# A change to a kernel

A Trainium2 kernel in raw Bass. Each change is traced through the code before it is run; then its result is given, and at the end why.

## The inputs

The reference program's inputs, by name, type and shape:

~~~text
L0_attn_x: float32 [8, 2048, 512]
L0_attn_Wq: float32 [512, 512]
L0_attn_Wk: float32 [512, 512]
L0_attn_Wv: float32 [512, 512]
L0_attn_Wo: float32 [512, 512]
L0_attn_Wg: float32 [512, 512]
L0_attn_Wb: float32 [512, 16]
L0_attn_cq_w: float32 [512, 4]
L0_attn_cq_b: float32 [512]
L0_attn_ck_w: float32 [512, 4]
L0_attn_ck_b: float32 [512]
L0_attn_cv_w: float32 [512, 4]
L0_attn_cv_b: float32 [512]
L0_attn_nw: float32 [32]
L0_ffn_weight: float32 [512, 512]
L0_ffn_bias: float32 [512]
~~~

## The kernel

This version passes the check below. Parts that the changes do not touch are left out, as marked.

~~~python
from contextlib import ExitStack
import concourse.bass as bass
from concourse import mybir
F32 = mybir.dt.float32
U32 = mybir.dt.uint32
ALU = mybir.AluOpType
ACT = mybir.ActivationFunctionType
AX_X = mybir.AxisListType.X
P = 128
D = 512
C = 32
H4 = P // C
Q4 = D // P
G = 256
NC = G // C
NT = G // P
TAPS = 4
BATCH = 8
# ... lines 19 to 27 left out
    def __init__(self, sem, per, first_group=0):
        self.sem, self.per = sem, per
        self.credit = (SLACK + first_group) * per
    def after(self, group, n):
        k, c = group
        return k * (2 * self.per) + ((c + SLACK) * self.per + n)
def back(group, n):
    return (group[0], group[1] - n)
def parity(group):
    return group[1] % 2
def index(group):
    return group[0] * 2 + group[1]
def build(nc, x, Wq, Wk, Wv, Wo, Wg, Wb, cq_w, cq_b, ck_w, ck_b, cv_w, cv_b, nw, Wf, bias, out):
    groups = x.shape[0] * x.shape[1] // G
    with ExitStack() as ctx:
        def sb(name, shape, dt=F32):
            return ctx.enter_context(nc.sbuf_tensor(name, [P] + shape, dt))
        signals = []
        def signal(name, per, first_group=0):
            s = Signal(ctx.enter_context(nc.semaphore(name)), per, first_group)
            signals.append(s)
            return s
        def sem(name):
            return ctx.enter_context(nc.semaphore(name))
# ... lines 52 to 54 left out
        w_b = sb("w_b", [Q4, P])
# ... lines 56 to 63 left out
        x_in = sb("x_in", [NT, D])
# ... lines 65 to 68 left out
        beta = sb("beta", [Q4, NC])
        raw = [sb(f"raw{p}", [2, TAPS - 1 + G]) for p in range(2)]
        acc = [sb(f"acc{p}", [2, G]) for p in range(2)]
        hist = sb("hist", [BATCH, 3, Q4, TAPS - 1])
        kq = [sb(f"kq{p}", [2, Q4, G]) for p in range(2)]
# ... lines 74 to 80 left out
        neg_b = [sb(f"neg_b{p}", [Q4, NC]) for p in range(2)]
# ... lines 82 to 84 left out
        p_t = [sb(f"p_t{p}", [Q4, NC, C]) for p in range(2)]
        k_tok = [sb(f"k_tok{p}", [Q4, NC, C]) for p in range(2)]
        v_tok = sb("v_tok", [Q4, NC, C])
        a_v = [sb(f"a_v{p}", [Q4, NC, C]) for p in range(2)]
        inv = sb("inv", [C, C])
        outer = sb("outer", [16 * 16])
        inv_t = sb("inv_t", [Q4 * NC, C])
        state_all = sb("state_all", [BATCH, Q4, C])
        state = [sb(f"state{p}", [Q4, C]) for p in range(2)]
# ... lines 94 to 96 left out
        gate = [sb(f"gate{p}", [Q4, G]) for p in range(2)]
        o_tok = [sb(f"o_tok{p}", [NC, Q4, C]) for p in range(2)]
# ... lines 99 to 103 left out
        x_res = sb("x_res", [NT, D])
        y_sb = sb("y_sb", [NT, D])
        x_1 = [sb(f"x_1{p}", [NT, D]) for p in range(2)]
        z_q = sb("z_q", [NT, D])
# ... lines 108 to 114 left out
        f_sb = sb("f_sb", [NT, D])
        norms = ["ln1", "lny", "ln2", "lnf"]
        bn = {n: sb("bn_" + n, [NT, 6]) for n in norms}
        mv = {n: sb("mv_" + n, [NT, 2]) for n in norms}
        ve = {n: sb("ve_" + n, [NT]) for n in norms}
        rstd = {n: sb("rstd_" + n, [NT]) for n in norms}
        shift = {n: sb("shift_" + n, [NT]) for n in norms}
        bank = [ctx.enter_context(nc.psum_tensor(f"bank{b}", [P, D], F32)) for b in range(BANKS)]
        chain_ps = ctx.enter_context(nc.psum_tensor("chain_ps", [P, D], F32))
        o_ps = [ctx.enter_context(nc.psum_tensor(f"o_ps{p}", [P, D], F32)) for p in range(2)]
        x_loaded = signal("x_loaded", 16)
        res_loaded = signal("res_loaded", 16)
        stored = signal("stored", 16)
        norm_made = {n: signal("norm_" + n, 4, f) for n, f in zip(norms, (0, -2, -2, -3))}
        rstd_made = {n: signal("rstd_" + n, 4, f) for n, f in zip(norms, (0, -2, -2, -3))}
        normed = {n: signal("normed_" + n, 2, f) for n, f in zip(norms, (0, -2, -2, -3))}
        xt_full = signal("xt_full", 2)
        beta_full = signal("beta_full", 1)
        proj_full = signal("proj_full", 6)
        gram_full = signal("gram_full", 4)
        gate_full = signal("gate_full", 2)
        z_full = signal("z_full", NC, -1)
        u_full = signal("u_full", NC, -1)
        s_full = signal("s_full", NC, -1)
        o_full = signal("o_full", NC, -1)
# ... lines 140 to 151 left out
        y_made = signal("y_made", 2, -2)
# ... lines 153 to 155 left out
        scales_made = signal("scales_made", 8)
        gram_made = signal("gram_made", 8)
        ktok_made = signal("ktok_made", 1)
        vtok_made = signal("vtok_made", 1)
# ... lines 160 to 167 stand in the diff
        o_stat = signal("o_stat", 3, -2)
        quant_made = signal("quant_made", 10, -3)
        f_made = signal("f_made", 2, -3)
        kscale_made = signal("kscale_made", 3)
# ... lines 172 to 174 left out
        x1_made = signal("x1_made", 2, -2)
        out_made = signal("out_made", 2, -3)
        held = sem("held")
        weights_in = sem("weights_in")
        init_pool = sem("init_pool")
        init_dve = sem("init_dve")
        wq_chain = sem("wq_chain")
# ... lines 182 to 194 stand in the diff
        emptied = {"beta": (tanh_made, 0, 1)}
        for n in range(2):
            emptied[f"x{n}"] = (xt_made, 0, n + 1)
            emptied[f"d{n}"] = (dt_made, 3, n + 1)
            emptied[f"f{n}"] = (f_made, 3, n + 1)
            emptied[f"y{n}"] = (y_made, 2, n + 1)
# ... lines 201 to 205 left out
        stage_of = {"x": "front", "b": "front", "k": "front", "q": "front", "v": "front",
                    "d": "last", "f": "last", "y": "tail", "g": "front"}
        def stage(name):
            return "front" if name.startswith("gram") else stage_of[name[0]]
        def bank_before(name, body, stages_by_body):
            n = order.index(name)
# ... lines 212 to 218 left out
        ALL = ("front", "back", "tail", "last")
        END = [("back", "tail", "last"), ("tail", "last"), ("last",)]
# ... lines 221 to 231 left out
        def rows(view, group):
            g = index(group)
            n = g % BATCH * steps_t + g // BATCH
            return view[n] if isinstance(n, int) else view[bass.ds(n, 1)].rearrange("o p s d -> (o p) s d")
        def slot(group):
            g = index(group) + BATCH
            n = g % BATCH
            return bass.ds(n, 1)
# ... lines 240 to 243 left out
        def _(sp):
# ... lines 245 to 247 left out
            sp.dma_start(x_in[:], rows(x_g, (0, 0))).then_inc(x_loaded.sem, 16)
            for name, w in zip("qkvg", (Wq, Wk, Wv, Wg)):
# ... lines 250 to 258 left out
            sp.dma_start(bias_row[:], bias.rearrange("(o n) -> o n", o=1).broadcast_to([P, D])).then_inc(weights_in, 16)
# ... lines 260 to 263 left out
            def load_next(i):
                sp.wait_ge(normed["ln1"].sem, normed["ln1"].after(i, 2))
                sp.dma_start(x_in[:], rows(x_g, (i[0], i[1] + 1))).then_inc(x_loaded.sem, 16)
            def load_residual(g):
                sp.wait_ge(x1_made.sem, x1_made.after(back(g, 1), 2))
                sp.dma_start(x_res[:], rows(x_g, g)).then_inc(res_loaded.sem, 16)
            def store(g):
                sp.wait_ge(out_made.sem, out_made.after(g, 2))
                sp.dma_start(rows(out_g, g), f_sb[:]).then_inc(stored.sem, 16)
# ... lines 273 to 291 left out
        def _(pe):
# ... lines 293 to 308 left out
            def turn_x(g, n, body, by_body):
                b = open_bank(f"x{n}", body, by_body)
                pe.wait_ge(normed["ln1"].sem, normed["ln1"].after(g, n + 1))
# ... lines 312 to 314 left out
            def project_beta(g, body, by_body):
                b = open_bank("beta", body, by_body)
                pe.wait_ge(xt_made.sem, xt_made.after(g, 2))
                for kc in range(Q4):
                    last = pe.matmul(b[:, 0:G], w_b[:, kc], x_t[:, kc], start=(kc == 0), stop=(kc == Q4 - 1))
# ... lines 320 to 332 left out
            def gram(q, g, body, by_body):
# ... lines 334 to 336 left out
                for c in range(NC):
                    for h in range(H4):
                        r = slice(C * h, C * h + C)
                        last = pe.matmul(b[r, c], kq[parity(g)][r, 0, q, C * c:C * c + C],
                                         kq[parity(g)][r, :, q, C * c:C * c + C], start=True, stop=True)
                last.then_inc(gram_full.sem, 1)
            def tiles(dst, lhs, rhs_of, first=None, stop=True):
                for q in range(Q4):
                    for h in range(H4):
                        r = slice(C * h, C * h + C)
                        start = True if first is None else (first and q == 0)
                        last = pe.matmul(dst[r, C * q:C * q + C], lhs(r, q), rhs_of(r, q), start=start, stop=stop,
                                         skip_group_check=first is not None)
                return last
            def read_state(g, c):
                if c == 0:
                    pe.wait_ge(state_got.sem, state_got.after(g, 1))
                else:
                    pe.wait_ge(state_made.sem, state_made.after(g, c))
                pe.sem_inc(held, 1)
                key, st = kq[parity(g)], state[c % 2]
                tiles(chain_ps, lambda r, q: key[r, 0, q, C * c:C * c + C], lambda r, q: st[r, q]).then_inc(z_full.sem, 1)
                pe.wait_ge(o_made.sem, o_made.after(g, c - 1))
                pe.sem_inc(held, 1)
                tiles(o_ps[c % 2], lambda r, q: key[r, 1, q, C * c:C * c + C], lambda r, q: st[r, q], first=True, stop=False)
            def solve(g, c):
# ... lines 363 to 366 left out
                tiles(chain_ps, lambda r, q: inv_t[r, q * NC + c], lambda r, q: rhs[r, q]).then_inc(u_full.sem, 1)
            def update(g, c):
                pe.wait_ge(u_made.sem, u_made.after(g, c + 1))
                pe.sem_inc(held, 1)
                p = parity(g)
                tiles(chain_ps, lambda r, q: k_tok[p][r, q, c], lambda r, q: u_sb[r, q]).then_inc(s_full.sem, 1)
                tiles(o_ps[c % 2], lambda r, q: p_t[p][r, q, c], lambda r, q: u_sb[r, q], first=False).then_inc(o_full.sem, 1)
# ... lines 374 to 397 left out
            def body(i, stages, by_body):
                g0, g1, g2, g3 = (back(i, n) for n in range(4))
                for c in range(NC):
                    for n, step in enumerate((read_state, solve, update)):
                        if "back" in stages:
                            step(g1, c)
                        for item in plan[3 * c + n].split():
# ... lines 405 to 408 left out
                            if name == "beta":
# ... lines 410 to 414 left out
                            elif name[0] == "d":
                                turn_d(g3, int(name[1]), i, by_body)
                            elif name[0] == "f":
                                linear(g3, int(name[1]), kcs, i, by_body)
                            elif name[0] == "y":
                                project_out(g2, int(name[1]), kcs, i, by_body)
# ... lines 421 to 425 left out
        def _(act):
# ... lines 427 to 440 left out
            def beta_half_tanh(g):
                act.wait_ge(beta_full.sem, beta_full.after(g, 1))
                act.wait_ge(scales_made.sem, scales_made.after(back(g, 1), 1))
                act.activation(beta_tanh[:], bank[bank_no["beta"]][:, 0:G], ACT.Tanh, scale=0.5).then_inc(tanh_made.sem, 1)
# ... lines 445 to 449 left out
            def first_tap(g, item):
                t, half = item // 2, item % 2
                name = "kqv"[t] + str(half)
                b = bank[bank_no[name]][:].rearrange("p (m t) -> p m t", m=2)
                act.wait_ge(proj_full.sem, proj_full.after(g, item + 1))
                act.wait_ge(conv_made.sem, conv_made.after(g, 6 * (item - 1)))
                act.activation(raw[item % 2][:, :, TAPS - 1:TAPS - 1 + G], b, ACT.Copy).then_inc(raw_made.sem, 1)
                act.wait_ge(silu_made.sem, silu_made.after(g, item - 1))
                for m in range(2):
                    ch = 2 * half + m
                    act.activation(acc[item % 2][:, m], b[:, m], ACT.Identity, scale=conv_w[:, t, ch, TAPS - 1:TAPS],
                                   bias=conv_b[:, t, ch:ch + 1]).then_inc(tap_made.sem, 1)
            def silu(g, item):
                t, half = item // 2, item % 2
                act.wait_ge(conv_made.sem, conv_made.after(g, 6 * (item + 1)))
                if item == 0:
                    act.wait_ge(o_full.sem, o_full.after(back(g, 2), NC))
                if item == 4:
                    act.wait_ge(vtok_made.sem, vtok_made.after(back(g, 1), 1))
                dst = v_ch[:, 2 * half:2 * half + 2] if t == 2 else kq[parity(g)][:, t, 2 * half:2 * half + 2]
                act.activation(dst, acc[item % 2][:], ACT.Silu).then_inc(silu_made.sem, 1)
            def square_of(g, t):
                act.wait_ge(silu_made.sem, silu_made.after(g, 2 * t + 2))
                if t == 0:
                    act.wait_ge(o_stat.sem, o_stat.after(back(g, 2), 1))
                else:
                    act.wait_ge(scales_made.sem, scales_made.after(g, 3))
                act.activation(square[:].rearrange("p q c t -> p q (c t)"), kq[parity(g)][:, t], ACT.Square).then_inc(square_made.sem, 1)
            def gate_silu(g, half):
                act.wait_ge(gated.sem, gated.after(back(g, 2), 1))
                act.wait_ge(gate_full.sem, gate_full.after(g, half + 1))
                act.activation(gate[parity(g)][:, 2 * half:2 * half + 2],
                               bank[bank_no[f"g{half}"]][:].rearrange("p (m t) -> p m t", m=2), ACT.Silu).then_inc(gate_made.sem, 1)
            def move_o(g, c):
                if c == 0:
                    act.wait_ge(o_norm.sem, o_norm.after(back(g, 2), 2))
                act.wait_ge(o_full.sem, o_full.after(g, c + 1))
                act.activation(o_tok[parity(g)][:, c], o_ps[c % 2][:, 0:P].rearrange("p (q v) -> p q v", q=Q4), ACT.Copy).then_inc(o_made.sem, 1)
            def square_o(g):
                act.wait_ge(o_made.sem, o_made.after(g, NC))
                act.wait_ge(scales_made.sem, scales_made.after(last_front(back(g, -1)), 7))
                act.activation(square[:].rearrange("p a b v -> p (a b v)"),
                               o_tok[parity(g)][:].rearrange("p c q v -> p (c q v)"), ACT.Square).then_inc(osq_made.sem, 1)
            def move_y(g, n):
                act.wait_ge(x1_made.sem, x1_made.after(back(g, 1), n + 1))
                act.wait_ge(y_full.sem, y_full.after(g, n + 1))
                act.activation(y_sb[:, n], bank[bank_no[f"y{n}"]][:], ACT.Copy).then_inc(y_made.sem, 1)
            def norm_rows(name, g, dst, src):
                act.wait_ge(rstd_made[name].sem, rstd_made[name].after(g, 4))
                for n in range(NT):
                    act.activation(dst[:, n], src[:, n], ACT.Identity, scale=rstd[name][:, n:n + 1],
                                   bias=shift[name][:, n:n + 1]).then_inc(normed[name].sem, 1)
            def norm_x(g):
                act.wait_ge(xt_full.sem, xt_full.after(back(g, 1), 2))
                norm_rows("ln1", g, x_n, x_in)
            def norm_x1(g):
                act.wait_ge(quant_made.sem, quant_made.after(back(g, 1), 10))
                norm_rows("ln2", g, z_q, x_1[parity(g)])
            norm_x((0, 0))
            def body(i, stages, by_body):
                g0, g1, g2, g3 = (back(i, n) for n in range(4))
                front, rec, tail, end = (s in stages for s in ALL)
                if front:
                    move_x(g0, 0)
                    move_x(g0, 1)
                if tail:
# ... lines 516 to 526 stand in the diff
                if front:
                    first_tap(g0, 2)
                    silu(g0, 1)
                    square_of(g0, 0)
                    first_tap(g0, 3)
                    silu(g0, 2)
                if end:
                    move_d(g3, 0)
                    move_d(g3, 1)
                if rec:
# ... lines 537 to 567 stand in the diff
                    gate_silu(g0, 1)
                if end:
                    norm_rows("lnf", g3, f_sb, f_sb)
                if rec:
                    move_o(g1, 7)
# ... lines 573 to 579 stand in the diff
            dve.memset(q_term[1][:], 1.0)
            dve.drain().then_inc(init_dve, 1)
            dve.wait_ge(init_dve, 1)
            dve.wait_ge(weights_in, 16 * n_weight_dmas)
            wb_in = x_t[:].rearrange("p a b -> p (a b)")[:, 0:Q4 * 16].rearrange("p (c q h) -> p c h q", c=Q4, q=Q4)
            wb_out = w_b[:].rearrange("p c (h r) -> p c h r", h=H4)
# ... lines 586 to 591 stand in the diff
                blocks = "p s (b e) -> p (s b) e"
                flat = "p s b -> p (s b)"
                t, st = z_q[:].rearrange("p s n -> p (s n)"), step_q[:].rearrange("p s n -> p (s n)")
                steps = (
                    lambda: dve.tensor_reduce(amax[:].rearrange(flat), src[:].rearrange(blocks, e=C), AX_X, ALU.max,
                                              apply_absolute_value=True),
                    lambda: dve.tensor_scalar(scale_q[:], amax[:], 1.0 / FP6_MAX, EPS_MX, ALU.mult, ALU.max),
                    lambda: dve.reciprocal(inv_scale[:], scale_q[:]),
                    lambda: dve.tensor_tensor(z_q[:].rearrange(blocks, e=C), src[:].rearrange(blocks, e=C),
                                              per_block(inv_scale[:].rearrange(flat)), ALU.mult),
                    lambda: dve.tensor_scalar(st.bitcast(U32), t.bitcast(U32), 0x7F800000, None, ALU.bitwise_and),
                    lambda: dve.tensor_scalar(st, st, 1.0, None, ALU.max),
                    lambda: dve.scalar_tensor_tensor(t, st, -2.0 ** -23, t, ALU.mult, ALU.add),
                    lambda: dve.scalar_tensor_tensor(t, st, ROUND, t, ALU.mult, ALU.add),
                    lambda: dve.scalar_tensor_tensor(t, st, -ROUND, t, ALU.mult, ALU.add),
                    lambda: dve.tensor_tensor(x_d[:].rearrange(blocks, e=C), z_q[:].rearrange(blocks, e=C),
                                              per_block(scale_q[:].rearrange(flat)), ALU.mult),
# ... lines 609 to 616 left out
            dve.drain().then_inc(prepared, 1)
            def norm_stats(name, g, n, src, ready):
                s = norm_made[name]
                dve.wait_ge(*ready)
# ... lines 621 to 631 stand in the diff
                ms = slice(2 * half, 2 * half + 2)
                kept = hist[:, slot(g), t, ms]
# ... lines 634 to 639 stand in the diff
                dve.wait_ge(tap_made.sem, tap_made.after(g, 2 * item + 2))
                for j in range(TAPS - 1):
                    for m in range(2):
                        if j:
# ... lines 644 to 649 stand in the diff
                dve.transpose(beta_tok[:].rearrange("p c q -> p (c q)"), beta_tanh[:]).then_inc(s.sem, 1)
                dve.wait_ge(s.sem, s.after(g, 1))
                dve.wait_ge(kscale_made.sem, kscale_made.after(back(g, 1), 2))
                dve.tensor_scalar(beta[:].rearrange("p q c -> p c q"), beta_tok[:, :, 0:Q4], 0.5, 0.5,
                                  ALU.mult, ALU.add).then_inc(s.sem, 1)
            def key_scales(g):
                s = scales_made
                dve.wait_ge(square_made.sem, square_made.after(g, 1))
                dve.tensor_reduce(ssk[:].rearrange("p q c -> p (q c)"), square[:].rearrange("p q c t -> p (q c) t"), AX_X,
                                  ALU.add, apply_transpose=True).then_inc(s.sem, 1)
                dve.wait_ge(s.sem, s.after(g, 3))
                dve.tensor_scalar(ssk_eps[:], ssk[:], EPS_L2, None, ALU.add).then_inc(s.sem, 1)
# ... lines 662 to 664 left out
                dve.scalar_tensor_tensor(neg_b[parity(g)][:], beta[:], -1.0, rk2[:], ALU.mult, ALU.mult).then_inc(s.sem, 1)
            def query_term(g):
                s = scales_made
                dve.wait_ge(square_made.sem, square_made.after(g, 2))
                dve.tensor_reduce(ssq[:].rearrange("p q c -> p (q c)"), square[:].rearrange("p q c t -> p (q c) t"), AX_X,
                                  ALU.add, apply_transpose=True).then_inc(s.sem, 1)
                dve.wait_ge(s.sem, s.after(g, 7))
                dve.tensor_scalar(q_term[parity(g)][:].rearrange("p c q -> p q c"), ssq[:], EPS_RMS * C,
                                  EPS_RMS * C * EPS_L2, ALU.mult, ALU.add).then_inc(s.sem, 1)
            def take_gram(g, q):
# ... lines 675 to 677 left out
                dve.wait_ge(inv_begun.sem, inv_begun.after(back(g, 1), 1))
                dve.tensor_tensor(neg_b_gram[:, NC * q:NC * q + NC], b[:, :, 0], per_block(neg_b[parity(g)][:, q]),
                                  ALU.mult).then_inc(gram_made.sem, 1)
                dve.wait_ge(o_full.sem, o_full.after(back(g, 2), NC))
                dve.tensor_tensor(p_t[parity(g)][:, q], b[:, :, 1], mask_incl[:, None, :].broadcast_to([P, NC, C]),
                                  ALU.mult).then_inc(gram_made.sem, 1)
            def turn_keys(g):
                dve.wait_ge(silu_made.sem, silu_made.after(g, 2))
                dve.wait_ge(s_full.sem, s_full.after(back(g, 2), NC))
                dve.transpose(k_tok[parity(g)][:].rearrange("p q c t -> p (q c t)"),
                              kq[parity(g)][:, 0].rearrange("p q t -> p (q t)")).then_inc(ktok_made.sem, 1)
# ... lines 689 to 692 left out
                dve.transpose(v_tok[:].rearrange("p q c t -> p (q c t)"),
                              v_ch[:].rearrange("p q t -> p (q t)")).then_inc(vtok_made.sem, 1)
            def begin_inverse(g):
                dve.wait_ge(gram_masked.sem, gram_masked.after(g, Q4))
# ... lines 697 to 724 stand in the diff
                dve.wait_ge(s.sem, s.after(g, 2 * c))
                dve.tensor_tensor(z_scaled[:], chain_ps[:, 0:P].rearrange("p (q v) -> p q v", q=Q4), per_block(neg_b[p][:, :, c]),
                                  ALU.mult).then_inc(s.sem, 1)
                if c == 0:
# ... lines 729 to 731 left out
                dve.tensor_tensor(rhs[:], a_v[p][:, :, c], z_scaled[:], ALU.add).then_inc(s.sem, 1)
            def make_u(g, c):
                dve.wait_ge(u_full.sem, u_full.after(g, c + 1))
                dve.tensor_tensor(u_sb[:], chain_ps[:, 0:P].rearrange("p (q v) -> p q v", q=Q4), rhs[:], ALU.add)\
                   .then_inc(u_made.sem, 1)
            def make_state(g, c):
                if c == 0:
                    dve.wait_ge(state_got.sem, state_got.after(g, 1))
# ... lines 740 to 746 stand in the diff
                dve.wait_ge(osq_made.sem, osq_made.after(g, 1))
                dve.tensor_reduce(o_mean[:].rearrange("p c q -> p (c q)"), square[:].rearrange("p a b v -> p (a b) v"),
                                  AX_X, ALU.add).then_inc(s.sem, 1)
                dve.wait_ge(s.sem, s.after(g, 1))
                dve.wait_ge(o_norm.sem, o_norm.after(back(g, 1), 1))
                dve.scalar_tensor_tensor(o_var[:], o_mean[:], 1.0 / C, q_term[parity(g)][:], ALU.mult, ALU.add)\
                   .then_inc(s.sem, 1)
            def turn_o(g):
                s = o_stat
                dve.wait_ge(o_norm.sem, o_norm.after(g, 2))
# ... lines 757 to 766 stand in the diff
                for n in part:
                    if n == 4:
                        dve.wait_ge(gated.sem, gated.after(g, 1))
                    if n == 0:
                        dve.wait_ge(normed["ln2"].sem, normed["ln2"].after(g, 2))
                    else:
                        dve.wait_ge(s.sem, s.after(g, n))
                    if n == 9:
                        dve.wait_ge(dt_full.sem, dt_full.after(back(g, 1), 2))
                    steps[n]().then_inc(s.sem, 1)
            def add_bias(g, n):
# ... lines 778 to 840 stand in the diff
        @block.gpsimd
        def _(pool):
            for t, value in ((ident, 0.0), (mask_incl, 1.0), (minus_half, -0.5)):
                pool.memset(t[:], value).then_inc(init_pool, 1)
# ... lines 845 to 848 left out
            for mask, base, sign in ((mask_incl, 0, 1), (mask_rows, -1, -1)):
                for h in range(H4):
                    r = slice(C * h, C * h + C)
                    pool.wait_ge(init_pool, 5 + h + (H4 if mask is mask_rows else 0))
# ... lines 853 to 856 left out
            def make_rstd(name, g):
                s = rstd_made[name]
                pool.wait_ge(norm_made[name].sem, norm_made[name].after(g, 4))
                pool.sem_inc(held, 1)
                pool.tensor_scalar(ve[name][:], mv[name][:, :, 1], EPS_LN, None, ALU.add).then_inc(s.sem, 1)
                pool.wait_ge(s.sem, s.after(g, 1))
                pool.wait_ge(normed[name].sem, normed[name].after(back(g, 1), 2))
                pool.tensor_tensor(rstd[name][:], ve[name][:], minus_half[:, 0:NT], ALU.pow).then_inc(s.sem, 1)
                pool.wait_ge(s.sem, s.after(g, 2))
                pool.tensor_tensor(shift[name][:], mv[name][:, :, 0], rstd[name][:], ALU.mult).then_inc(s.sem, 1)
                pool.wait_ge(s.sem, s.after(g, 3))
                pool.sem_inc(held, 1)
                pool.tensor_scalar(shift[name][:], shift[name][:], -1.0, None, ALU.mult).then_inc(s.sem, 1)
            def key_norms(g):
# ... lines 871 to 875 left out
                pool.tensor_tensor(a_scale[:], beta[:], rk[:], ALU.mult).then_inc(s.sem, 1)
            def blocks_times(dst, src, scale):
                return pool.tensor_tensor(dst.rearrange("p a b e -> p (a b) e"), src.rearrange("p a b e -> p (a b) e"),
                                          scale.rearrange("p a b -> p (a b)")[:, :, None].broadcast_to([P, Q4 * NC, C]), ALU.mult)
            def scale_values(g):
# ... lines 881 to 884 left out
                blocks_times(a_v[parity(g)][:], v_tok[:], a_scale[:]).then_inc(s.sem, 1)
            def mask_gram(g, q):
                pool.wait_ge(gram_made.sem, gram_made.after(g, 2 * q + 1))
                m = neg_b_gram[:, NC * q:NC * q + NC]
                pool.tensor_tensor(m, m, mask_rows[:, None, :].broadcast_to([P, NC, C]), ALU.mult).then_inc(gram_masked.sem, 1)
            def scale_o(g):
# ... lines 891 to 897 left out
                blocks_times(o_scaled, o_tok[parity(g)][:], o_rstd[:]).then_inc(s.sem, 1)
            def gate_o(g):
# ... lines 900 to 902 left out
                pool.tensor_tensor(o_gated[:], o_ch.rearrange("p q c t -> p q (c t)"), gate[parity(g)][:], ALU.mult)\
                    .then_inc(gated.sem, 1)
            def add_residual(g):
                pool.wait_ge(res_loaded.sem, res_loaded.after(g, 16))
                pool.wait_ge(out_made.sem, out_made.after(back(g, 2), 2))
                for n in range(NT):
                    pool.wait_ge(normed["lny"].sem, normed["lny"].after(g, n + 1))
                    pool.tensor_tensor(x_1[parity(g)][:, n], y_sb[:, n], x_res[:, n], ALU.add).then_inc(x1_made.sem, 1)
            def add_x1(g):
                for n in range(NT):
                    pool.wait_ge(normed["lnf"].sem, normed["lnf"].after(g, n + 1))
                    pool.tensor_tensor(f_sb[:, n], f_sb[:, n], x_1[parity(g)][:, n], ALU.add).then_inc(out_made.sem, 1)
            make_rstd("ln1", (0, 0))
            def body(i, stages, by_body):
                g0, g1, g2, g3 = (back(i, n) for n in range(4))
                front, rec, tail, end = (s in stages for s in ALL)
                if tail:
                    scale_o(g2)
                    gate_o(g2)
                if front:
                    mask_gram(g0, 0)
                    mask_gram(g0, 1)
                    mask_gram(g0, 2)
                    mask_gram(g0, 3)
                    make_rstd("ln1", back(g0, -1))
                    key_norms(g0)
                if tail:
                    make_rstd("lny", g2)
                    add_residual(g2)
                if front:
                    scale_values(g0)
                if tail:
                    make_rstd("ln2", g2)
                if end:
                    make_rstd("lnf", g3)
                    add_x1(g3)
            bodies(pool, body)
_INS = ['L0_attn_x', 'L0_attn_Wq', 'L0_attn_Wk', 'L0_attn_Wv', 'L0_attn_Wo', 'L0_attn_Wg', 'L0_attn_Wb', 'L0_attn_cq_w',
        'L0_attn_cq_b', 'L0_attn_ck_w', 'L0_attn_ck_b', 'L0_attn_cv_w', 'L0_attn_cv_b', 'L0_attn_nw', 'L0_ffn_weight',
        'L0_ffn_bias']
def kernel(**inputs):
    import numpy as _np
    import concourse.bacc as _bacc
    from concourse import mybir as _mybir
    from concourse.bass_utils import run_bass_kernel_spmd as _run
# ... lines 948 to 958 left out
~~~

## The check

Each version is built for the chip and then run in the instruction-level simulator with its race detector on. The run must end, and the outputs must be finite and agree with the reference within bounds. A version can fail by a data race, a semaphore race, a deadlock, NaN or inf, wrong values, a read of memory that it has not written, or a refusal by the build. The simulator fills memory that was never written with NaN and refuses most reads of bytes that still belong to an earlier tile.

## Change 1, to the kernel above

~~~diff
--- before.py
+++ after.py
@@ -160,8 +160,7 @@
         inv_begun = signal("inv_begun", 1)
         inv_step = signal("inv_step", 2 * (C - 2))
         invt_made = signal("invt_made", 1)
-        state_got = signal("state_got", 1, -1)
-        state_put = signal("state_put", 1, -1)
+        state_got = signal("state_got", 1)
         rhs_made = signal("rhs_made", 2 * NC, -1)
         u_made = signal("u_made", NC, -1)
         state_made = signal("state_made", NC, -1)
@@ -182,13 +181,13 @@
         wt_full = sem("wt_full")
         wt_moved = sem("wt_moved")
         prepared = sem("prepared")
-        plan = ("x0 x1", "k0.0", "k0.1 beta",
-                "k1.0 k1.1", "q0.0", "q0.1 q1.0",
-                "q1.1", "d0 d1 v0.0", "gram0",
-                "gram1", "gram2", "gram3",
-                "v0.1", "y0.0 y0.1", "y1.0",
-                "y1.1 v1.0", "v1.1", "f0.0 f0.1",
-                "f1.0", "f1.1", "g0.0 g0.1",
+        plan = ("x0 x1", "k0.0", "k0.1",
+                "k1.0 k1.1", "q0.0 beta", "q0.1 q1.0",
+                "q1.1", "d0 d1 v0.0", "gram0 v0.1",
+                "gram1 y0.0", "gram2 y0.1", "gram3 y1.0",
+                "y1.1", "v1.0", "v1.1",
+                "f0.0", "f0.1", "f1.0",
+                "f1.1", "g0.0", "g0.1",
                 "g1.0", "g1.1", "")
         order = list(dict.fromkeys(item.split(".")[0] for slot_items in plan for item in slot_items.split()))
         bank_no = {name: n % BANKS for n, name in enumerate(order)}
@@ -516,11 +515,11 @@
                     square_o(g2)
                 if front:
                     first_tap(g0, 0)
-                    beta_half_tanh(g0)
                 if rec:
                     move_o(g1, 0)
                 if front:
                     first_tap(g0, 1)
+                    beta_half_tanh(g0)
                     silu(g0, 0)
                 if rec:
                     move_o(g1, 1)
@@ -537,31 +536,30 @@
                     move_o(g1, 2)
                 if front:
                     silu(g0, 3)
+                    first_tap(g0, 4)
                     square_of(g0, 1)
-                if rec:
-                    move_o(g1, 3)
-                if front:
-                    first_tap(g0, 4)
                 if tail:
                     move_y(g2, 0)
                 if rec:
-                    move_o(g1, 4)
+                    move_o(g1, 3)
                 if tail:
                     move_y(g2, 1)
                 if front:
+                    norm_x(back(g0, -1))
+                if rec:
+                    move_o(g1, 4)
+                if front:
                     first_tap(g0, 5)
                     silu(g0, 4)
-                    norm_x(back(g0, -1))
                 if tail:
                     norm_rows("lny", g2, y_sb, y_sb)
                 if rec:
                     move_o(g1, 5)
                 if front:
                     silu(g0, 5)
+                    gate_silu(g0, 0)
                 if rec:
                     move_o(g1, 6)
-                if front:
-                    gate_silu(g0, 0)
                 if tail:
                     norm_x1(g2)
                 if front:
@@ -573,7 +571,7 @@
             bodies(act, body)
         @block.vector
         def _(dve):
-            for t in (inv_t, k_tok[1], p_t[1], kq[1], a_v[1], neg_b[1], state_all, hist, o_tok[0], o_tok[1], gate[0], gate[1],
+            for t in (inv_t, k_tok[1], p_t[1], kq[1], a_v[1], neg_b[1], state_all, state[0], hist, o_tok[0], o_tok[1], gate[0], gate[1],
                       x_res, x_1[0], x_1[1], z_q, w_b):
                 dve.memset(t[:], 0.0)
             dve.memset(q_term[0][:], 1.0)
@@ -586,6 +584,10 @@
             for kc in range(Q4):
                 dve.tensor_copy(wb_out[:, kc, :, 0:Q4], wb_in[:, kc])
             dve.tensor_scalar(w_o[:], w_o[:], nw_col[:], None, ALU.mult)
+            def weave(*parts):
+                parts = list(parts)
+                while parts:
+                    parts = [p for p in parts if next(p, parts) is not parts]
             def per_block(view):
                 return view[:, :, None].broadcast_to([P, view.shape[1], C])
             def quantise(src):
@@ -621,11 +623,12 @@
                 if n == 0:
                     dve.wait_ge(rstd_made[name].sem, rstd_made[name].after(back(g, 1), 4))
                 dve.bn_stats(bn[name][:, n], src[:, n]).then_inc(s.sem, 1)
+                yield
                 dve.wait_ge(s.sem, s.after(g, 2 * n + 1))
                 dve.sem_inc(held, 1)
                 dve.bn_aggr(mv[name][:, n], bn[name][:, n]).then_inc(s.sem, 1)
             def norm_x_stats(g, n):
-                norm_stats("ln1", g, n, x_in, (x_loaded.sem, x_loaded.after(g, 16)))
+                return norm_stats("ln1", g, n, x_in, (x_loaded.sem, x_loaded.after(g, 16)))
             def convolve(g, item):
                 t, half = item // 2, item % 2
                 r, a = raw[item % 2], acc[item % 2]
@@ -634,6 +637,7 @@
                 kept = kept.rearrange("p o m j -> p (o m) j")
                 dve.wait_ge(conv_made.sem, conv_made.after(g, 6 * (item - 1)))
                 dve.tensor_scalar(r[:, :, 0:TAPS - 1], kept, 1.0, None, ALU.mult).then_inc(hist_moved.sem, 1)
+                yield
                 dve.wait_ge(raw_made.sem, raw_made.after(g, item + 1))
                 dve.wait_ge(hist_moved.sem, hist_moved.after(g, 2 * item + 1))
                 dve.tensor_scalar(kept, r[:, :, G:G + TAPS - 1], 1.0, None, ALU.mult).then_inc(hist_moved.sem, 1)
@@ -644,6 +648,7 @@
                             dve.wait_ge(conv_made.sem, conv_made.after(g, 6 * item + 2 * (j - 1) + m + 1))
                         dve.scalar_tensor_tensor(a[:, m], r[:, m, j:j + G], conv_w[:, t, 2 * half + m, j:j + 1], a[:, m],
                                                  ALU.mult, ALU.add).then_inc(conv_made.sem, 1)
+                        yield
             def make_beta(g):
                 s = scales_made
                 dve.wait_ge(tanh_made.sem, tanh_made.after(g, 1))
@@ -697,28 +702,31 @@
                 dve.wait_ge(invt_made.sem, invt_made.after(back(g, 1), 1))
                 dve.transpose(inv[:].rearrange("p i j -> p j i"),
                               neg_b_gram[:].rearrange("p u j -> p j u")).then_inc(inv_begun.sem, 1)
-            def eliminate(g, j):
-                n = C - 1 - j
+            def eliminate(g, js):
                 s = inv_step
-                o = outer[:, 0:n * j].rearrange("p (i c) -> p i c", c=j)
-                if j == 1:
-                    dve.wait_ge(inv_begun.sem, inv_begun.after(g, 1))
-                else:
-                    dve.wait_ge(s.sem, s.after(g, 2 * j - 2))
-                dve.tensor_tensor(o, inv[:, j + 1:, j:j + 1].broadcast_to([P, n, j]),
-                                  inv[:, j:j + 1, 0:j].broadcast_to([P, n, j]), ALU.mult).then_inc(s.sem, 1)
-                dve.wait_ge(s.sem, s.after(g, 2 * j - 1))
-                dve.tensor_tensor(inv[:, j + 1:, 0:j], inv[:, j + 1:, 0:j], o, ALU.add).then_inc(s.sem, 1)
+                for j in js:
+                    n = C - 1 - j
+                    o = outer[:, 0:n * j].rearrange("p (i c) -> p i c", c=j)
+                    if j == 1:
+                        dve.wait_ge(inv_begun.sem, inv_begun.after(g, 1))
+                    else:
+                        dve.wait_ge(s.sem, s.after(g, 2 * j - 2))
+                    dve.tensor_tensor(o, inv[:, j + 1:, j:j + 1].broadcast_to([P, n, j]),
+                                      inv[:, j:j + 1, 0:j].broadcast_to([P, n, j]), ALU.mult).then_inc(s.sem, 1)
+                    yield
+                    dve.wait_ge(s.sem, s.after(g, 2 * j - 1))
+                    dve.tensor_tensor(inv[:, j + 1:, 0:j], inv[:, j + 1:, 0:j], o, ALU.add).then_inc(s.sem, 1)
+                    yield
             def turn_inverse(g):
                 dve.wait_ge(inv_step.sem, inv_step.after(g, 2 * (C - 2)))
                 dve.wait_ge(u_full.sem, u_full.after(back(g, 1), NC))
                 dve.transpose(inv_t[:].rearrange("p u i -> p i u"), inv[:]).then_inc(invt_made.sem, 1)
+            def kept_state(g):
+                return state_all[:, slot(g)].rearrange("p o q v -> p (o q) v")
             def get_state(g):
-                dve.wait_ge(state_put.sem, state_put.after(back(g, 1), 1))
-                dve.tensor_scalar(state[0][:], state_all[:, slot(g)].rearrange("p o q v -> p (o q) v"), 1.0, None, ALU.mult).then_inc(state_got.sem, 1)
-            def put_state(g):
-                dve.wait_ge(state_made.sem, state_made.after(g, NC))
-                dve.tensor_scalar(state_all[:, slot(g)].rearrange("p o q v -> p (o q) v"), state[0][:], 1.0, None, ALU.mult).then_inc(state_put.sem, 1)
+                dve.wait_ge(state_made.sem, state_made.after(back(g, 1), NC - 1))
+                dve.wait_ge(o_full.sem, o_full.after(back(g, 1), NC - 1))
+                dve.tensor_scalar(state[0][:], kept_state(g), 1.0, None, ALU.mult).then_inc(state_got.sem, 1)
             def make_rhs(g, c):
                 p, s = parity(g), rhs_made
                 dve.wait_ge(z_full.sem, z_full.after(g, c + 1))
@@ -740,7 +748,8 @@
                 else:
                     dve.wait_ge(state_made.sem, state_made.after(g, c))
                 dve.wait_ge(s_full.sem, s_full.after(g, c + 1))
-                dve.tensor_tensor(state[(c + 1) % 2][:], chain_ps[:, 0:P].rearrange("p (q v) -> p q v", q=Q4), state[c % 2][:],
+                new = state[(c + 1) % 2][:] if c < NC - 1 else kept_state(g)
+                dve.tensor_tensor(new, chain_ps[:, 0:P].rearrange("p (q v) -> p q v", q=Q4), state[c % 2][:],
                                   ALU.add).then_inc(state_made.sem, 1)
             def o_variance(g):
                 s = o_stat
@@ -757,10 +766,10 @@
                 dve.wait_ge(quant_made.sem, quant_made.after(back(g, 1), 9))
                 dve.transpose(o_ch.rearrange("p q c t -> p c q t"), o_scaled).then_inc(s.sem, 1)
             def norm_y_stats(g, n):
-                norm_stats("lny", g, n, y_sb, (y_made.sem, y_made.after(g, n + 1)))
+                return norm_stats("lny", g, n, y_sb, (y_made.sem, y_made.after(g, n + 1)))
             def norm_x1_stats(g):
                 for n in range(NT):
-                    norm_stats("ln2", g, n, x_1[parity(g)], (x1_made.sem, x1_made.after(g, n + 1)))
+                    yield from norm_stats("ln2", g, n, x_1[parity(g)], (x1_made.sem, x1_made.after(g, n + 1)))
             def quantise_part(g, part):
                 s = quant_made
                 steps = quantise(z_q)
@@ -778,63 +787,68 @@
                 dve.wait_ge(stored.sem, stored.after(back(g, 1), 16))
                 dve.wait_ge(f_full.sem, f_full.after(g, n + 1))
                 dve.tensor_tensor(f_sb[:, n], bank[bank_no[f"f{n}"]][:], bias_row[:], ALU.add).then_inc(f_made.sem, 1)
-                norm_stats("lnf", g, n, f_sb, (f_made.sem, f_made.after(g, n + 1)))
+                yield from norm_stats("lnf", g, n, f_sb, (f_made.sem, f_made.after(g, n + 1)))
             for n in range(NT):
-                norm_x_stats((0, 0), n)
+                weave(norm_x_stats((0, 0), n))
             def body(i, stages, by_body):
                 g0, g1, g2, g3 = (back(i, n) for n in range(4))
                 front, rec, tail, end = (s in stages for s in ALL)
-                def front_part(n):
-                    if n in (3, 5, 6, 8, 14, 17):
-                        convolve(g0, (3, 5, 6, 8, 14, 17).index(n))
+                def front_part(n, *beside):
+                    if n in (4, 5, 6, 8):
+                        beside += (convolve(g0, (4, 5, 6, 8).index(n)),)
+                    if n in (14, 17):
+                        beside += (convolve(g0, 4 + (n - 14) // 3),)
+                    if n in (7, 13):
+                        beside += (norm_x_stats(back(g0, -1), (n - 7) // 6),)
+                    if n == 13:
+                        begin_inverse(g0)
+                    if n >= 13:
+                        js = (1, 4, 7, 11, 14, 16, 19, 21, 23, 26, C - 1, C - 1)[n - 13:n - 11]
+                        beside += (eliminate(g0, range(*js)),)
+                    weave(*beside)
                     if n == 4:
                         make_beta(g0)
-                    if n in (7, 12):
-                        norm_x_stats(back(g0, -1), (n - 7) // 5)
                     if n == 9:
                         key_scales(g0)
                     if 9 <= n < 13:
                         take_gram(g0, n - 9)
                     if n == 10:
                         turn_keys(g0)
-                    if n == 12:
+                    if n == 11:
                         query_term(g0)
-                    if n == 13:
-                        begin_inverse(g0)
                     if n == 19:
                         turn_values(g0)
-                    eliminated = (1, 4, 8, 10, 13, 15, 17, 19, 21, 24, 28, C - 1)
-                    if n > 12:
-                        for j in range(eliminated[n - 13], eliminated[n - 12]):
-                            eliminate(g0, j)
+                    if n == 22:
+                        get_state(g0)
                 def tail_part(n):
-                    if n == 4:
+                    if n == 1:
                         o_variance(g2)
                     if n == 7:
                         turn_o(g2)
-                    if n in (15, 17):
-                        norm_y_stats(g2, (n - 15) // 2)
+                    if n in (15, 16):
+                        return (norm_y_stats(g2, n - 15),)
                     if n == 20:
-                        norm_x1_stats(g2)
+                        return (norm_x1_stats(g2),)
+                    return ()
                 def last_part(n):
-                    if n in (0, 1, 2, 4):
-                        quantise_part(g3, {0: range(0, 4), 1: range(4, 7), 2: range(7, 9), 4: range(9, 10)}[n])
+                    if n in (0, 1, 2, 3, 5):
+                        quantise_part(g3, {0: range(0, 3), 1: range(3, 4), 2: range(4, 7), 3: range(7, 9), 5: range(9, 10)}[n])
                     if n in (18, 21):
-                        add_bias(g3, (n - 18) // 3)
-                if rec:
-                    get_state(g1)
+                        return (add_bias(g3, (n - 18) // 3),)
+                    return ()
                 for c in range(NC):
                     for n, step in enumerate((make_rhs, make_u, make_state)):
                         if rec:
                             step(g1, c)
+                        beside = ()
                         if end:
-                            last_part(3 * c + n)
+                            beside += last_part(3 * c + n)
                         if tail:
-                            tail_part(3 * c + n)
+                            beside += tail_part(3 * c + n)
                         if front:
-                            front_part(3 * c + n)
-                if rec:
-                    put_state(g1)
+                            front_part(3 * c + n, *beside)
+                        else:
+                            weave(*beside)
                 if front:
                     turn_inverse(g0)
             bodies(dve, body)
~~~

### Trace

1. Hunks in diff order.
- Signals: `state_got` gets first group 0 in place of -1, and `state_put` goes.
- Plan: beta, v0.1, y0, y1, v1, f and g change slots, so the order of names and the bank map change.
- ACT body: `beta_half_tanh`, `first_tap(4)`, `move_y`, `norm_x` and `gate_silu(0)` move against the `move_o` calls.
- DVE memsets: `state[0]` is added.
- `weave` is new. `norm_stats`, `convolve`, `eliminate`, `norm_x1_stats` and `add_bias` become generators.
- `put_state` goes. `get_state` moves to the front part at n=22, and `make_state` for c=7 writes `kept_state(g)`.
- DVE body: `o_variance`, `query_term`, the quantise parts, the norm statistics and the elimination ranges move.

2. Does `weave` run every generator to its end? `next(p, parts) is not parts` yields None while the generator lives and returns the list once it ends, so it is dropped only then. `norm_x_stats` and `norm_y_stats` return generators. `last_part` and `tail_part` return tuples on every path. No call of a generator function is left undriven.

3. Elimination ranges: `(1, 4, 7, 11, 14, 16, 19, 21, 23, 26, 31, 31)[n-13:n-11]` gives (1,4) at n=13, (14,16) at n=17, (26,31) at n=22 and (31,31), empty, at n=23. So j runs 1..30, which is 60 increments and equals `2 * (C - 2)`. The outer product of j waits 2j-2, so the add that read `outer` has finished. The largest `n * j` is 240, inside 256.

4. Convolve items: n=4,5,6,8 give 0..3, and 14 and 17 give 4 and 5. Quantise parts 0..2, 3, 4..6, 7..8, 9 cover all ten. `turn_o` at n=7 waits `quant_made` 9, reached at n=3. `o_variance` at n=1 waits `osq_made`, which ACT makes near its body's start. Its read of `q_term` comes ahead of the write at n=11, with `turn_o`'s wait on `o_norm` in between.

5. Banks. With eight banks less `chain_ps` and two `o_ps`, five rotate (the `BANKS` line is left out). The order is x0 x1 k0 k1 q0 | beta q1 d0 d1 v0 | gram0 gram1 y0 gram2 gram3 | y1 v1 f0 f1 g0 | g1. The new tight one is gram3 after v0: PE slot 11 needs both taps of item 4. ACT makes them after `silu(3)` (DVE n=8) and v0.1 (PE slot 8). Neither needs slot 11, so there is no cycle. y1 after gram0 needs DVE n=9, f0 after y0 needs `move_y(0)`, and y0.1 is in slot 10. These also close. The `proj_full` order k0 k1 q0 q1 v0 v1 is kept.

6. Can the ACT moves deadlock? PE `read_state(g, c)` waits `o_made.after(g, c - 1)`. For c=4 this needs `move_o` 0..2, and for c=6 it needs `move_o(4)`, which follows `norm_x`. `norm_x` needs Pool's `make_rstd("ln1")`, which needs DVE n=13, which needs `u_full` 5 from PE slot 13. Slot 18 is not involved. `gate_silu(0)` before `move_o(6)` needs g0.1 in slot 20, while slot 21 needs only `move_o` 0..5. No cycle appears.

7. Credit of `state_got`. The memsets of parity-1 buffers and the negative first groups indicate that body (0,0) runs the back stage for group (0,-1) on zeros. Its wait is `state_got.after((0,-1), 1)` = SLACK-1+1 = SLACK, and the new credit is (SLACK+0)*1 = SLACK. It is met at once. `state[0]` is read there before any `get_state`, and the added memset supplies zero. Group (0,0) then waits SLACK+1, which comes from the `get_state` of body (0,0) at n=22.

8. `get_state(g0)` at n=22 writes `state[0]`. Its last readers are `make_state(g1, 6)` and PE's c=6 reads. The waits on `state_made` 7 and `o_full` 7 of the previous group cover both. `make_state(g1, 7)` reads `state[1]` and writes slot(g1), another row of `state_all`. The state buffers themselves are safe.

9. What else did the removed chain order? Before, `put_state` waited `state_made.after(g, NC)`, and the next `get_state` waited `state_put`, so `state_got` of the next group implied that `make_state(g, 7)` had finished. That instruction reads `chain_ps[:, 0:P]`. Now `state_got` for g0 is posted at n=22, while `make_state(g1, 7)` is issued at n=23.

10. Follow PE over the body boundary. Slot 23 is `update(g1, 7)`: `tiles(chain_ps, ...)` increments `s_full`, then the `o_ps` tiles are issued. `plan[23]` is "". The next body's slot 0 is `read_state` with c=0, which waits only `state_got.after(g, 1)`. It then issues `tiles(chain_ps, ...).then_inc(z_full.sem, 1)`, writing columns 0..127 of the same bank. The wait on `o_made` stands after those tiles and concerns `o_ps`.

11. Is another wait on PE's path able to cover it? For c>0 the branch waits `state_made.after(g, c)`, which covers the previous chunk's read of `chain_ps`. For c=0 no wait names `state_made` of the previous group at 8. Of `state_made`, the `get_state` increment requires only 7, i.e. c=6. DVE's `make_state(g1, 7)` can start only after `s_full` 8, when PE has already passed the update's first tiles. At that moment `state_got` is normally already posted, so PE goes through 16 `o_ps` tiles and straight into `chain_ps`. DVE's read and PE's write are then unordered. Engines are independent streams synchronised only by semaphores (the Trainium skill, the architecture page). Its PSUM page states that a TensorE write against a VectorE read in one bank and quadrant is not arbitrated and raises a collision. The lines of `bodies` are left out, so a barrier at a loop edge is not visible. With parity taken from `group[1]` and two groups per k, adjacent bodies inside an iteration still meet this path.

12. Weighing. Loop counts, bank rotation, credits and queue order close. The open place is `chain_ps` between `make_state(g1, 7)` and the next group's `read_state` at c=0. The order was carried only by the removed put and get chain, and the new early `get_state` does not carry it. The first meeting is at the change from group (0,-1) to group (0,0), before any value comparison. The forecast is a data race on that PSUM bank, reported by the race detector.

Verdict before the run: it fails with a data race (chance of passing: 7 in 100).

### Result

The version failed with a data race.

~~~text
PsumBankConflict: PSUM bank conflict (core 0): PE WRITE(chain_ps) and the earlier DVE READ(chain_ps) both use PSUM bank 5, partitions 0-31, and nothing orders them: the earlier instruction is DVE instruction #240 and engine PE is only synchronized with DVE instructions through #239.
Prior Instruction I-4644 : DVE TensorTensor out=[dt.float32@state_all_set:R[DVE_tmp_4651][[1024, 128], [1, 128]]] in=[dt.float32@chain_ps_set:[[512, 128], [1, 128]], dt.float32@state1_set:[[128, 128], [1, 128]]] op=AluOpType.add  update:S[state_made]++1
Current Instruction I-1378 :  PE Matmult out=[dt.float32@chain_ps_set:[[512, 32], [1, 32]]] in=[dt.float32@state0_set:[[128, 32], [1, 32]], dt.float32@kq0_set:[[2048, 32], [1, 32]]] start_tensor_calc=True stop_tensor_calc=True tile_size=(32, 32) tile_position=(0, 0) 
~~~

## Trying a fix

Steps 9 to 11 found it: the message's PE write of `chain_ps`, reading `state0`, is `read_state` at c=0; DVE #240, reading `state1`, is `make_state(g, 7)`, while PE is synchronized only through #239. PE must wait for the previous group's `state_made` 8.

~~~diff
--- before.py
+++ after.py
@@ -351,4 +351,5 @@
                 if c == 0:
                     pe.wait_ge(state_got.sem, state_got.after(g, 1))
+                    pe.wait_ge(state_made.sem, state_made.after(back(g, 1), NC))
                 else:
                     pe.wait_ge(state_made.sem, state_made.after(g, c))
~~~

The wait orders `make_state(g, 7)`'s read before the next z tiles, while `get_state` stays early. For group (0,-1) it asks (SLACK-1)*NC, exactly the initial credit. It closes no cycle: DVE's eighth update needs only `s_full` 8, which PE posts before the wait. Later `state_made` increments follow PE's next `s_full`, so the count is safe. The remaining risk is a fault in the reordered stages or bank rotation that the first message hid. Chance of passing: 86 in 100.

The patched version passed the check.

The run confirms that the one added wait orders the pair and causes no deadlock; the patched version was not run on a chip. The patch cures the fault. PE gives up issuing the next group's first z tiles before the c=7 add is done, and `get_state` stays early. The forecast's "needs only `s_full` 8" is false: `make_state` at c=7 also waits `state_made.after(g, c)`, DVE's own seventh increment, which adds no cycle.

## Why change 1 failed

The deciding rule is that two engines' uses of one PSUM bank and quadrant must be ordered, so that they never meet; it is in the message and in the Trainium skill's PSUM page. Before the change, `put_state` waited for `state_made` at NC and the next `get_state` for `state_put`, so `state_got` implied that the last read was over.

On a chip. By that page the kernel would be harmed: TensorE writing while VectorE reads one bank and quadrant is not arbitrated, raises an error and spoils the read. PE could also overwrite the sums first. Not run on a chip.

The trace in hindsight. The trace's forecast was right. Steps 9 to 11 decided it, and they hold. The `kq0` operand fits step 12's place, group (0,-1) to (0,0), though the message does not name the group.

The failing result shows that nothing in the unprinted `bodies` orders the reported pair. Step 5 rested on the left-out `BANKS` line, and `chain_ps` in bank 5 agrees with its five rotating banks. Step 7 inferred from the memsets and the negative first groups that group (0,-1) runs. The failing run ended in the race, so it left the deadlock checks of steps 5 and 6 open. The patched version keeps every move of the change and ran to its end, which bears them out for the checked run.

To carry over. When a buffer's save and restore chain is removed or a restore is issued earlier, check what else its semaphore ordered: here the last chunk's read of a shared PSUM bank before the next group's first write.
